# A change to a kernel

A Trainium2 kernel in raw Bass. Each change is traced through the code before it is run; then its result is given, and at the end why.

## The inputs

From the reference program:

~~~python
kernel_name = 'mk_gnn_preln_d4_gnn_r32_9aa2c1'
~~~

The reference program's inputs, by name, type and shape:

~~~text
x: float32 [3125, 256]
src: int32 [50000]
dst: int32 [50000]
edge_attr_5: float32 [50000, 5]
edge_weight: float32 [50000]
L0_gnn_edge_rep: float32 [6250, 256]
L0_gnn_W1: float32 [512, 256]
L0_gnn_g1: float32 [256]
L0_gnn_b1: float32 [256]
L0_gnn_W2a: float32 [256, 512]
L0_gnn_g2a: float32 [512]
L0_gnn_b2a: float32 [512]
L0_gnn_W2b: float32 [512, 256]
L0_gnn_g2b: float32 [256]
L0_gnn_b2b: float32 [256]
L0_gnn_epsilon: float32 []
L1_gnn_lin0_w: float32 [256, 256]
L1_gnn_lin0_b: float32 [256]
L1_gnn_conv_w: float32 [3, 256, 256]
L2_gnn_weight: float32 [256, 256]
L2_gnn_attn_l: float32 [4, 64]
L2_gnn_attn_r: float32 [4, 64]
L3_gnn_W1: float32 [256, 256]
L3_gnn_b1: float32 [256]
L3_gnn_W2: float32 [256, 256]
L3_gnn_b2: float32 [256]
L3_gnn_wa1: float32 [256]
L3_gnn_ba1: float32 [1]
L3_gnn_wa2: float32 [256]
L3_gnn_ba2: float32 [1]
~~~

## The kernel

This version passes the check below. Parts that the changes do not touch are left out, as marked.

~~~python
from contextlib import ExitStack
import concourse.bass as bass
from concourse import mybir
ALU = mybir.AluOpType
ACT = mybir.ActivationFunctionType
F32 = mybir.dt.float32
F32R = mybir.dt.float32r
BF16 = mybir.dt.bfloat16
F16 = mybir.dt.float16
U8 = mybir.dt.uint8
I32 = mybir.dt.int32
AX_X = mybir.AxisListType.X
P = 128
N = 3125
E = 50000
H = 256
NT = -(-N // P)
# ... lines 18 to 22 left out
JH = H // P
NG = 7
NCH = 392
# ... lines 26 to 30 left out
KS = 440
NPASS = KS // 8
KQ = KS // 2
PAT = 17152
assert GRP * NG == NCH and NBAT * 8 == NCH and NPASS * 8 == KS and (NCH * P + NT * (2 * P - 1)) // (2 * P) <= KQ
BN_EPS = 1e-5
SPARE = NP * LD
TINY = 1e-20
HEADS = 4
OC = H // HEADS
XW = H + 2 * HEADS
GROUPS = ((0, 4), (4, 3))
UW = 2 * BLK
RING = 6
ROWS = 4
ALPHA = 0.9
VECS = (("g2a", 4), ("b2a", 4), ("g2b", 2), ("b2b", 2), ("lin0_b", 2), ("ab1", 2), ("wa1", 2))
V0 = {name: sum(n for _, n in VECS[:k]) for k, (name, _) in enumerate(VECS)}
LOADS = 6 + len(VECS) + 2
NPAIR = -(-NT // 2)
OUTT = 8
assert (NT - 1) % OUTT == 0
LG = 5
AHEAD = 1
DRAIN_AT = 3
NSPLIT = NT // LG
SORT_G = -(-NBAT // 3)
P1_G = [i for i in range(NPASS) if (i + 1) * (GRP - SORT_G) // NPASS > i * (GRP - SORT_G) // NPASS]
# ... lines 59 to 65 stand in the diff
    def on(self, ins, by=1):
        ins.then_inc(self.sem, by)
        self.n += by
        return self.n + self.extra
def wait(eng, sem, value):
    if isinstance(value, int) and value <= 0:
        return
    eng.wait_ge(sem, value)
def unit_blocks(gi, h):
    b0, nb = GROUPS[gi]
    return range(b0 + 2 * h, min(b0 + nb, b0 + 2 * h + 2))
def unit_keys(gi, h):
    return [(GROUPS[gi][0], j, b) for j in range(JH) for b in unit_blocks(gi, h)]
def group_keys(gi):
    return unit_keys(gi, 0) + unit_keys(gi, 1)
def psum_plan():
    tg = [(j, g) for g in range(-(-NT // 4)) for j in range(JH)]
    pairs = [(g,) for g in range(-(-NT // 2))]
    dense = [key for gi in range(len(GROUPS)) for key in group_keys(gi)]
    plan = []
    def add(stage, keys, who):
# ... lines 87 to 118 left out
def gnn_kernel(nc, x, src, dst, edge_weight, edge_rep, W1, g1, b1, W2a, g2a, b2a, W2b, g2b, b2b,
# ... lines 120 to 127 left out
    with ExitStack() as ctx:
        def sb(name, shape, dt=F32):
            return ctx.enter_context(nc.sbuf_tensor(name, shape, dt))
        def sem(name):
            return ctx.enter_context(nc.semaphore(name))
        ctx.enter_context(nc.allow_non_contiguous_dma(reason="channel vectors onto partitions"))
# ... lines 134 to 146 left out
        def rounded(name, at, n):
            return nc.alloc_sbuf_tensor_at(name, [P, n], F32R, offset=reg_at + 4 * at)
        def typed(name, at, n, dt):
            return nc.alloc_sbuf_tensor_at(name, [P, n], dt, offset=at)
        def view(at, *dims):
            n = 1
            for d in dims:
                n *= d
            v = reg[:, at:at + n]
            if len(dims) == 1:
                return v
            if len(dims) == 2:
                return v.rearrange("p (a b) -> p a b", a=dims[0])
            return v.rearrange("p (a b c) -> p a b c", a=dims[0], b=dims[1])
        RA, RB, RC, RD, RE, RF = (k * W_ for k in range(6))
        x_nat = view(RA, NT, H)
        g_nat = view(RB, NT, H)
        gT = view(RC, JH, NP)
# ... lines 165 to 173 left out
        assert PAY2 + 16 * NT <= RING * UW and NCH <= 16 * NT <= BLK
# ... lines 175 to 177 left out
        assert NT * NCH <= 4 * LW
        pay2 = ring_t[:, PAY2:PAY2 + NCH]
        hw = [ring_t[:, o:o + 16 * NT].rearrange("p (k f) -> p k f", k=8) for o in (0, PAY2)]
        raw_src = view(RC, 4, P).bitcast(I32)
        raw_dst = view(RC + 4 * P, 4, P).bitcast(I32)
        raw_w = view(RC + 8 * P, 4, P)
        f_src, f_dst, cell_cp = view(RC + 12 * P, 4, P), view(RC + 16 * P, 4, P), view(RC + 20 * P, 4, P)
        q_nat, er_nat, erT = view(RD, NT, H), view(RE, NT, H), view(RF, JH, NP)
        q_low = rounded("q_low", RD, W_)
        en = view(RD, NT, H)
        F0 = RE
        unit_at = F0
        unit_hot = [typed(f"unit_hot{k}", reg_at + 4 * unit_at + 2 * k * 8 * P, 8 * P, BF16) for k in range(2)]
        at = F0 + 8 * P
        hot_s = [typed(f"hot_s{k}", reg_at + 4 * at + 2 * k * BLK, KS, BF16) for k in range(8)]; at += 4 * BLK
        hot_l = [typed(f"hot_l{k}", reg_at + 4 * at + 4 * k * P, 2 * P, BF16) for k in range(8)]; at += 8 * P
        lane, slot = view(at, NCH), view(at + NCH, NCH); at += 2 * NCH
        int_a, int_b = view(at, NCH).bitcast(I32), view(at + NCH, NCH).bitcast(I32); at += 2 * NCH
        mean_row = view(at, H); at += H
        assert at <= F0 + W_
        tmp_s = [view(at + k * KS, KS) for k in range(2)]; at += 2 * KS
        low_sb = typed("low_sb", reg_at + 4 * at, 4 * P, BF16); at += 2 * P
# ... lines 200 to 210 stand in the diff
        zin = [view(F0 + 8 * H + k * 8 * H, 8, H) for k in range(3)]
        hot_d = [view(F0 + k * 8 * P, 8, P) for k in range(2)]
        var_t, mean_t = view(F0, H), view(F0 + H, H)
        uT, h2T, h3T = view(RD, JH, NP), view(RE, 2 * JH, NP), view(RD, JH, NP)
        lhs_at = ((RB, RE), (RB, RC), (RB, RC), (RB, RC), (RB, RE))
        DR = (NB - 1) * BLK
        rows_at = (tuple(RF + DR + k * UW for k in range(ROWS)),) * 4 + (
            (RF + LD, RF + LD + UW, RD + ROWS * UW, RD + (ROWS + 1) * UW),)
        assert DR + ROWS * UW <= W_ and LD + 2 * UW <= W_ and (ROWS + 2) * UW <= W_
        supT, x0T, dinv_row = view(RD, JH, NP), view(RE, JH, NP), view(RF, DR)
        gT2 = view(RF, JH, NP)
        xt_nat, xt_edge = view(RD, NT, XW), view(RD + NT * XW, NT, XW)
        mix = view(RD, NT, H)
        xiT, xj_nat, a1row = view(RD, JH, NP), view(RE, NT, H), view(RF, LD)
        att = [view(RD + k * UW, UW) for k in range(ROWS)]
        outT = view(RC, JH, NP)
        w1 = sb("w1", [P, 2 * JH, H])
        w1_flat = w1[:, :, :].rearrange("p a b -> p (a b)")
        wts_at = -(-nc.sbuf_base // 32) * 32
        wts = sb("wts", [P, 8 * H + 2 * XW + 6 * H + 6 * H])
        def weight(at, a, b):
            return wts[:, at:at + a * b].rearrange("p (a b) -> p a b", a=a)
# ... lines 233 to 248 left out
        t_hi, t_nlo, t_w, t_cell, t_c, t_wc, vals_c, pay1 = [table(k) for k in range(8)]
        dist = [dist0, pay1[:, 0:P]]
        cw4 = typed("cw4", wts_at + 4 * 8 * NCH, 4 * NCH, BF16)[:, :].rearrange("p (c f) -> p c f", f=4)
        assert 10 * NCH <= CONV
# ... lines 253 to 258 left out
        s_low = w1_flat[:, KS:2 * KS]
        ident = sb("ident", [P, P])
        ones = sb("ones", [P, P])
        cols = sb("cols", [P, P])
        prior = sb("prior", [P, P])
        after_p = sb("after_p", [P, P])
        steps = sb("steps", [P, KS], F16)
        absg, nb_row = sb("absg", [P, H]), sb("nb_row", [P, H])
        tile_ix = sb("tile_ix", [P, KQ], I32)
        consts = sb("consts", [P, 16])
        my_row, spare, k_col, t_col, neg_a = (
            consts[:, 0:1], consts[:, 1:1 + NG], consts[:, 8:12], consts[:, 12:16], sb("neg_a", [P, JH]))
        bases = sb("bases", [P, 4, NT])
        base_i = sb("base_i", [P, NT], I32)
        tot = sb("tot", [P, NT])
        acc = sb("acc", [P, 2 * NG])
        fin = sb("fin", [P, 4, NG])
        vec = sb("vec", [P, 24])
        stats = sb("stats", [P, 28, 6])
        mv = sb("mv", [P, NT, 2])
        sc = sb("sc", [P, 4, NT])
        dinv = sb("dinv", [P, NT])
        a2 = sb("a2", [P, NT])
        epsc = sb("epsc", [P, 4])
        i_src, i_dst = base_i, tot[:, :].bitcast(I32)
        el = sb("el", [P, NT, HEADS])
# ... lines 285 to 292 stand in the diff
            "memset_done", "consts_ready", "raw_ready", "x_loaded", "er_loaded", "w_loaded", "w1_loaded")
        g_loaded, w1_signed, zeroed_c, zeroed_w, conv_loaded = names(
            "g_loaded", "w1_signed", "zeroed_c", "zeroed_w", "conv_loaded")
        filled, drained_v, drained_a = names("filled", "drained_v", "drained_a")
        drained = {"V": drained_v, "A": drained_a}
        ln_var, ln_std, ln_scale, ln_out = names("ln_var", "ln_std", "ln_scale", "ln_out")
        centred, tables_stored, cells_ready_cp, cells_stored, raw_cvt = names(
            "centred", "tables_stored", "cells_ready_cp", "cells_stored", "raw_cvt")
        totals_ready, scanned, tables_ready = names("totals_ready", "scanned", "tables_ready")
        hot_ready, sorted_n, low_ready, dist_ready, hw_ready, deg_done = names(
            "hot_ready", "sorted_n", "low_ready", "dist_ready", "hw_ready", "deg_done")
        unit_ready, lanes_ready, q_high_ready, q_ready = names("unit_ready", "lanes_ready", "q_high_ready", "q_ready")
        r_loaded, same_ready, same_tot, cells_ready = names("r_loaded", "same_ready", "same_tot", "cells_ready")
        count_added, weight_added, pool_go = names("count_added", "weight_added", "pool_go")
        tile_col, tile_row, tile_ready = names("tile_col", "tile_row", "tile_ready")
        s_low_ready, s_ix_ready, low_T, low_copied, low_stored = names(
            "s_low_ready", "s_ix_ready", "low_T", "low_copied", "low_stored")
        gathered = [sem(f"gathered{k}") for k in range(8)]
        dr_loaded = [sem(f"dr_loaded{k}") for k in range(2)]
        oT_ready, zq_done, z_ready, sq_ready, z_acc = names("oT_ready", "zq_done", "z_ready", "sq_ready", "z_acc")
        z_stored = [sem(f"z_stored{k}") for k in range(2)]
# ... lines 314 to 332 left out
        def bcast(v, n):
            return v.unsqueeze(2).to_broadcast([v.shape[0], v.shape[1], n])
        def empty_bank(eng, g, also=()):
            eng.wait_ge(filled, g + 1)
            return ps[g % 8]
# ... lines 338 to 352 left out
        lhs_r = {at: rounded(f"lhs_r{at // W_}", at, W_) for at in sorted({at for pair in lhs_at for at in pair})}
        rows_r = {at: rounded(f"rows_r{k}", at, UW) for k, at in enumerate(sorted({at for pair in rows_at for at in pair}))}
        def lhs_split(pi, part):
            return lhs_r[lhs_at[pi][part]][:, :].rearrange("p (t c) -> p t c", c=H)
# ... lines 357 to 393 left out
        block = ctx.enter_context(nc.Block())
        @block.sync
        def _(sp):
            sp.wait_ge(memset_done, 1)
            full = 3 * P * P
            for raw, dram in ((raw_dst, dst), (raw_src, src), (raw_w, edge_weight)):
                sp.dma_start(raw[:, 0:3, :], dram[0:full].rearrange("(b p e) -> p b e", p=P, e=P)).then_inc(raw_ready, 16)
                sp.dma_start(raw[0:ROWS_E - 3 * P, 3, :], dram[full:ROWS_E * P].rearrange("(p e) -> p e", e=P)).then_inc(raw_ready, 16)
                sp.dma_start(raw[ROWS_E - 3 * P:ROWS_E - 3 * P + 1, 3, 0:LAST_E],
                             dram[ROWS_E * P:E].unsqueeze(0)).then_inc(raw_ready, 16)
            for dst_t, dram, s in ((x_nat, x, x_loaded), (er_nat, edge_rep[0:N], er_loaded)):
# ... lines 405 to 407 left out
                if s is x_loaded:
                    sp.dma_start(absg[:, :], g1.unsqueeze(0).to_broadcast([P, H])).then_inc(g_loaded, 16)
                    sp.dma_start(nb_row[:, :], b1.unsqueeze(0).to_broadcast([P, H])).then_inc(g_loaded, 16)
                    sp.dma_start(w1[:, :, :], W1.rearrange("(j p) n -> p j n", p=P)).then_inc(w1_loaded, 16)
            sp.dma_start(epsc[:, 0:1], epsilon.unsqueeze(0).to_broadcast([P, 1])).then_inc(g_loaded, 16)
# ... lines 413 to 415 left out
            wide = zeros.unsqueeze(1).to_broadcast([P, NB, BLK])
# ... lines 417 to 425 left out
            def load_cells(g):
                sp.wait_ge(same_ready, NG * g)
                sp.dma_start(cells_b, cells[g * NG:(g + 1) * NG].rearrange("a e -> (a e)").unsqueeze(0).to_broadcast([P, NG * P])).then_inc(r_loaded, 16)
            def load_low(i):
                if i >= 2:
                    sp.wait_ge(oT_ready, i - 1)
                sp.dma_start(dr[i % 2][:, :], low_rows_d[8 * i:8 * i + 8].rearrange("a e -> (a e)").unsqueeze(0).to_broadcast([P, 8 * P])).then_inc(dr_loaded[i % 2], 16)
            def store_z(s):
                sp.wait_ge(z_ready, 2 * s + 2)
                for q in (2 * s, 2 * s + 1):
                    sp.dma_start(zbuf[:, 2 * q:2 * q + 2, :],
                                 zz[q % 4][:, 0:2 * H].rearrange("p (a c) -> p a c", c=H)).then_inc(z_stored[s % 2], 16)
# ... lines 438 to 448 left out
            sp.wait_ge(z_acc, KQ)
            for i in range(NPASS):
# ... lines 451 to 454 left out
                sp.dma_start(zin[i % 3], zbuf[:, 8 * i:8 * i + 8, :]).then_inc(z_loaded[i % 3], 16)
# ... lines 456 to 469 left out
            sp.wait_ge(cells_ready, GRP)
# ... lines 471 to 484 left out
            sp.dma_start(epsc[:, 1:2], ba1.unsqueeze(0).to_broadcast([P, 1])).then_inc(w_loaded, 16)
            sp.dma_start(epsc[:, 2:3], ba2.unsqueeze(0).to_broadcast([P, 1])).then_inc(w_loaded, 16)
            for pi in range(4):
                stream(pi)
                if pi == 0:
                    sp.wait_ge(filled, number["Q", (12,)] + 1)
                    sp.dma_start(attn[:, 0, :], attn_l.rearrange("h d -> (h d)").unsqueeze(0).to_broadcast([P, H])).then_inc(gat_loaded, 16)
                    sp.dma_start(attn[:, 1, :], attn_r.rearrange("h d -> (h d)").unsqueeze(0).to_broadcast([P, H])).then_inc(gat_loaded, 16)
# ... lines 493 to 499 left out
            sp.dma_start(ab2row, ab2.unsqueeze(0).to_broadcast([P, H])).then_inc(gat_loaded, 16)
            sp.dma_start(wa2row, wa2.unsqueeze(0).to_broadcast([P, H])).then_inc(gat_loaded, 16)
# ... lines 502 to 511 left out
        def _(pool):
            pool.memset(ident[:, :], 0.0).then_inc(consts_ready, 1)
            pool.memset(ones[:, :], 1.0).then_inc(consts_ready, 1)
            pool.wait_ge(consts_ready, 2)
            pool.affine_select(out=ident[:, :], in_=ident[:, :], compare_op=ALU.not_equal, fill=1.0,
                               base=0, pattern=[[-1, P]], channel_multiplier=1).then_inc(consts_ready, 1)
            pool.iota(cols[:, :], [[1, P]], base=0, channel_multiplier=0, allow_small_or_imprecise_dtypes=True).then_inc(consts_ready, 1)
            pool.affine_select(out=prior[:, :], in_=ones[:, :], compare_op=ALU.is_gt, fill=0.0,
                               base=0, pattern=[[-1, P]], channel_multiplier=1).then_inc(consts_ready, 1)
            pool.affine_select(out=after_p[:, :], in_=ones[:, :], compare_op=ALU.is_gt, fill=0.0,
# ... lines 522 to 526 left out
            def add_count(k):
                if k % NG == 0:
                    pool.wait_ge(cells_ready, k // NG + 1)
                    wait(pool, count_added, 16 * k)
# ... lines 531 to 533 left out
            def add_weight(k):
                if k % NG == 0:
                    pool.wait_ge(cells_ready, k // NG + 1)
                    wait(pool, weight_added, 16 * k)
# ... lines 538 to 540 left out
            def gather(k):
                if k >= 8 and k % 2 == 0:
                    pool.wait_ge(z_ready, (k - 8) // 2 + 1)
# ... lines 544 to 558 left out
            add_counts(W_FROM)
            pool.wait_ge(zeroed_w, 16 * (NT + 1))
            while done_c < C_FIRST:
                add_counts(NG)
                add_weights(W_PER)
# ... lines 564 to 570 left out
            while done_c < NE:
                add_counts(NG)
                add_weights(W_MID)
# ... lines 574 to 578 left out
            for ix, dram in ((i_src, src), (i_dst, dst)):
                pool.dma_start(ix[:, 0:NT - 1], dram[0:full].rearrange("(t p) -> p t", p=P)).then_inc(gi_ready, 16)
                pool.dma_start(ix[0:LAST, NT - 1:NT], dram[full:N].unsqueeze(1)).then_inc(gi_ready, 16)
# ... lines 582 to 593 left out
        def _(act):
            act_step = Signal(ctx.enter_context(nc.semaphore("act_step")))
# ... lines 596 to 645 left out
            def load_cells(g):
                if g:
                    act.wait_ge(same_ready, NG * g)
                act.dma_start(cells_b, cells[g * NG:(g + 1) * NG].rearrange("a e -> (a e)").unsqueeze(0).to_broadcast([P, NG * P])).then_inc(r_loaded, 16)
# ... lines 650 to 662 left out
            for i in range(NBAT):
                act.wait_ge(unit_ready, i + 1)
                for c in range(8 * i, 8 * i + 8):
                    wait(act, sorted_n, c - 7)
                    h, u = hot_l[c % 8], unit_hot[i % 2][:, c % 8 * P:(c % 8 + 1) * P]
# ... lines 668 to 675 left out
            for i in range(NPASS):
                for q in range(4 * i, 4 * i + 4):
                    act.wait_ge(z_ready, q + 1)
                    act.activation(zz[q % 4][:, 2 * H:4 * H], zz[q % 4][:, 0:2 * H], ACT.Square).then_inc(sq_ready, 1)
                    for c in (2 * q, 2 * q + 1) if i < NBAT else ():
                        act.activation(dist[c % 2], cols[:, :], ACT.Abs, bias=t_nlo[:, c:c + 1]).then_inc(dist_ready, 1)
                        act.wait_ge(dist_ready, c + 1)
                        wait(act, deg_done, c - 3)
# ... lines 684 to 690 left out
            def high_lhs(pi, s, dest, got):
                act.wait_ge(lhs_in, lhs_step(pi, s))
                act.activation(dest, got, ACT.Copy).then_inc(lhs_high, 1)
            def high_step(pi, s):
                ts = slice(s * LG, (s + 1) * LG)
                got = en if pi == 0 else view(lhs_at[pi][1], NT, H)
                high_lhs(pi, s, lhs_split(pi, 0)[:, ts, :], got[:, ts, :])
# ... lines 698 to 775 left out
        def _(pe):
            def open_bank(g):
# ... lines 778 to 780 left out
                return ps[g % 8]
            def to_T(stage, src_nat, done, base, behind=None):
                for gi in range(-(-NT // 4)):
                    for j in range(JH):
                        bank = open_bank(number[stage, (j, gi)])
                        ts = tiles_of((gi,), 4)
                        for t in ts:
                            if done is not None:
                                pe.wait_ge(done, base + t + 1)
                            m = pe.transpose(bank[:, (t - ts[0]) * P:(t - ts[0] + 1) * P],
                                             src_nat[:, t, j * P:(j + 1) * P], ident[:, :])
# ... lines 792 to 824 left out
            def back(stage, src_T, block_ready=None, tail=None):
                for gi in range(-(-NT // 2)):
# ... lines 827 to 832 left out
                    for t in ts:
                        for j in range(JH):
                            o = (t - ts[0]) * H + j * P
                            m = pe.transpose(bank[:, o:o + P], src_T[:, j, t * P:(t + 1) * P], ident[:, :])
                    m.then_inc(filled, 1)
            def dense(pi):
                name = passes[pi]
                for q in range(pi * PU, (pi + 1) * PU):
# ... lines 841 to 849 left out
                    for j in range(JH):
                        lhs = [lhs_split(pi, part)[:, t, j * P:(j + 1) * P] for part in range(2)]
                        for part, rows in ((0, high), (0, low), (1, high)):
                            for b in blocks:
                                g = number[name, (GROUPS[gi][0], j, b)]
                                first = t == 0 and part == 0 and rows is high
                                last = t == NT - 1 and part == 1
                                bank = open_bank(g) if first else ps[g % 8]
                                c = (b - blocks[0]) * BLK
                                m = pe.matmul(bank[:, 0:BLK], lhs[part], rows[:, c:c + BLK], start=first, stop=last)
# ... lines 860 to 864 left out
            for f, (flat, ready) in enumerate(((f_dst, (raw_cvt, 1)), (f_src, (raw_cvt, 2)), (raw_w, (raw_ready, 16 * 9)))):
                bank = open_bank(number["ix", (f,)])
                pe.wait_ge(*ready)
                for b in range(4):
                    m = pe.transpose(bank[:, b * P:(b + 1) * P], flat[:, b, :], ident[:, :])
                m.then_inc(filled, 1)
            bank = open_bank(number["base", (0,)])
            pe.wait_ge(totals_ready, 1)
            pe.matmul(bank[:, 0:NT], after_p[:, :], tot[:, :], start=True, stop=True)
            pe.matmul(bank[:, 32:32 + NT], ones[:, :], tot[:, :], start=True, stop=True).then_inc(filled, 1)
            pe.wait_ge(er_loaded, 48)
            to_T("erT", er_nat, None, 0)
            pe.wait_ge(w1_signed, 1)
            pe.wait_ge(drained_a, nth[number["erT", (JH - 1, 6)]])
            node_rows("Q", erT, w1, base=JH)
            to_T("hT", g_nat, ln_out, 0)
            pe.wait_ge(drained_a, nth[number["hT", (JH - 1, 6)]])
            node_rows("P", gT, w1)
            for k, nat_t in enumerate((g_nat, q_nat)):
                bank = open_bank(number["mean", (k,)])
                pe.wait_ge(drained_a, nth[number["P" if k == 0 else "Q", (NPAIR - 1,)]])
                for t in range(NT):
                    m = pe.matmul(bank[:, 0:H], ones[:, :], nat_t[:, t, :], start=(t == 0), stop=(t == NT - 1))
                m.then_inc(filled, 1)
# ... lines 889 to 900 stand in the diff
                for c in range(8 * i, 8 * i + 8):
                    pe.wait_ge(lanes_ready, c + 1)
                    pe.wait_ge(hot_ready, c + 1)
                    for f in range(2):
                        m = pe.matmul(sort_bank[f][:, 0:KS], hot_l[c % 8][:, f * P:(f + 1) * P], hot_s[c % 8][:, :],
                                      start=(c == 0), stop=(c == NCH - 1), skip_group_check=True)
                    m.then_inc(sorted_n, 1)
                if i == 0:
                    pe.wait_ge(tile_col, 1)
                    for b in range(2):
                        m = pe.matmul(ps[7][:, b * P:(b + 1) * P], t_col[:, b:b + 1].to_broadcast([P, P]), ident[:, :],
                                      start=True, stop=True)
                    m.then_inc(tile_row, 1)
                if i % 3 == 0:
                    group_totals(i // 3)
            pe.wait_ge(s_low_ready, 1)
            for b, o in enumerate((0, P, 2 * P, KS - P)):
                m = pe.transpose(ps[6][:, b * P:(b + 1) * P], s_low[:, o:o + P], ident[:, :])
            m.then_inc(low_T, 1)
            pe.wait_ge(tile_ready, 1)
            pe.wait_ge(low_copied, 1)
            pe.wait_ge(q_ready, 1)
            q_high = lhs_r[RB][:, :].rearrange("p (t c) -> p t c", c=H)
# ... lines 924 to 937 stand in the diff
                if c % 8 == 0:
                    pe.wait_ge(hw_ready, c // 8 + 1)
                pe.wait_ge(low_ready, c + 1)
                pe.matmul(deg_bank[:, 0:2 * NT], low[c % 4], hw[c // 8 % 2][:, c % 8, :], start=(c == 0), stop=(c == NCH - 1),
                          skip_group_check=True).then_inc(deg_done, 1)
            for i in range(NPASS):
                for q in range(4 * i, 4 * i + 4):
                    add_q(q)
                    if i and i <= NBAT:
                        degrees(2 * q - 8)
# ... lines 948 to 962 stand in the diff
                pe.wait_ge(msg_ready, i + 1)
                for q in range(4 * i, 4 * i + 4):
                    wait(pe, en_added, q - 3)
                    for k in (2 * q, 2 * q + 1):
                        m = pe.matmul(ps[4 + q % 4][:, 0:H], hot_d[i % 2][:, k % 8, :], zin[i % 3][:, k % 8, :],
                                      start=(k % 2 == 0), stop=(k % 2 == 1))
                    m.then_inc(m_sum, 1)
            dense(0)
            pe.wait_ge(w_loaded, 16 * LOADS)
            node_cols("h2", w2a, uT, 2 * JH, JH, block_ready="agg0")
            node_cols("h3", w2b, h2T, JH, 2 * JH, ready=lambda k: (bnn_relu, k + 1))
            pe.wait_ge(bnn_relu, 3 * JH)
            pe.wait_ge(tail0, 1)
            back("back0", h3T)
            to_T("gT1", g_nat, ln_out, NT)
            pe.wait_ge(drained_a, nth[number["gT1", (JH - 1, 6)]])
            node_cols("x0", lin0, gT, JH, JH)
            pe.wait_ge(drained_a, nth[number["x0", (JH - 1, NB - 1)]])
            pe.wait_ge(sup_tail, 1)
            back("x0n", x0T)
            for gi in range(-(-NT // 4)):
                bank = open_bank(number["dinv", (gi,)])
                ts = tiles_of((gi,), 4)
                for t in ts:
                    m = pe.matmul(bank[:, (t - ts[0]) * P:(t - ts[0] + 1) * P],
                                  dinv[:, t:t + 1].to_broadcast([P, P]), ident[:, :], start=True, stop=True)
# ... lines 989 to 1011 left out
            for b in range(NB):
                bank = open_bank(number["a1", (b,)])
                for k in range(JH):
                    pe.wait_ge(xi_ready, k * NB + b + 1)
                    m = pe.matmul(bank[:, 0:BLK], vec[:, V0["wa1"] + k:V0["wa1"] + k + 1].to_broadcast([P, P]),
# ... lines 1017 to 1021 left out
        def _(v):
            step = Signal(ctx.enter_context(nc.semaphore("dve_step")))
            loop_signals = [step]
            def do(ins):
                v.wait_ge(step.sem, step.on(ins))
# ... lines 1027 to 1055 left out
            def add_pairs(stage, pairs):
                for gi in pairs:
                    ts, got = pair_bank(stage, gi)
                    emptied(v.tensor_tensor(x_nat[:, ts, :], x_nat[:, ts, :], got, ALU.add))
# ... lines 1060 to 1079 left out
            do(v.tensor_copy(t_hi, i_hi))
            do(v.scalar_tensor_tensor(t_nlo, t_hi, float(P), t_dst, ALU.mult, ALU.subtract))
# ... lines 1082 to 1092 left out
            spare_n = spare.unsqueeze(1).to_broadcast([P, GRP, NG])
# ... lines 1094 to 1098 left out
            do(v.memset(cw4[:, :, 0:1], 1.0))
            do(v.tensor_copy(cw4[:, :, 1], t_w))
            do(v.tensor_tensor(vals_c, t_w, cw4[:, :, 1], ALU.subtract))
            do(v.tensor_copy(cw4[:, :, 2], vals_c))
            do(v.tensor_tensor(vals_c, vals_c, cw4[:, :, 2], ALU.subtract))
            do(v.tensor_copy(cw4[:, :, 3], vals_c))
            for t in range(NT):
                last = v.tensor_scalar(masks[:, t * NCH:(t + 1) * NCH], t_hi, float(t), None, ALU.is_equal, ALU.add,
# ... lines 1107 to 1111 left out
            do(v.tensor_scalar(sign, absg[:, :], 0.0, None, ALU.is_ge))
            do(v.tensor_scalar(sign, sign, 2.0, -1.0, ALU.mult, ALU.add))
            do(v.tensor_tensor(absg[:, :], absg[:, :], sign, ALU.mult))
            v.wait_ge(w1_loaded, 16)
            v.tensor_tensor(w1[:, :, :], w1[:, :, :], sign.unsqueeze(1).to_broadcast([P, 2 * JH, H]), ALU.mult).then_inc(w1_signed, 1)
# ... lines 1117 to 1123 left out
            do(v.tensor_tensor_scan(chunks_to, ones[:, 0:NT], chunks_n, 0.0, ALU.mult, ALU.add))
# ... lines 1125 to 1129 left out
            do(v.tensor_tensor(begun, k_col.unsqueeze(2).to_broadcast([P, 4, NT]),
                               first.unsqueeze(1).to_broadcast([P, 4, NT]), ALU.is_ge))
            do(v.tensor_reduce(t_col, begun, AX_X, ALU.add))
            v.tensor_scalar(t_col, t_col, -1.0, None, ALU.add).then_inc(tile_col, 1)
            layernorm(0)
            one_n = ones[:, 0:1].to_broadcast([P, NCH])
            for t in range(NT):
                mask_t = masks[:, t * NCH:(t + 1) * NCH]
                do(v.tensor_tensor_scan(scan[t % 2], one_n, mask_t, at_0[:, t:t + 1], ALU.mult, ALU.add))
                last = v.copy_predicated(pos, mask_t, scan[t % 2])
            last.then_inc(scanned, 1)
            v.wait_ge(scanned, 1)
            v.wait_ge(filled, number["erT", (JH - 1, 6)] + 1)
            do(v.tensor_copy(int_a, pos))
            do(v.tensor_scalar(int_b, int_a, P - 1, None, ALU.bitwise_and))
            do(v.tensor_copy(lane, int_b))
            do(v.tensor_scalar(int_a, int_a, 7, None, ALU.arith_shift_right))
            do(v.tensor_copy(slot, int_a))
            def centre(k, nat_t):
                bank = empty_bank(v, number["mean", (k,)])
                v.tensor_scalar(mean_row, bank[:, 0:H], 1.0 / N, None, ALU.mult).then_inc(drained_v, 1)
                after(number["mean", (k,)])
                v.tensor_tensor(nat_t, nat_t, mean_row.unsqueeze(1).to_broadcast([P, NT, H]), ALU.subtract).then_inc(centred, 1)
# ... lines 1153 to 1171 stand in the diff
                v.wait_ge(r_loaded, 16 * (g + 1))
                wait(v, same_tot, g - 1)
                for k in range(NG):
                    o, w, c = k * (k + 1) // 2 * P, (k + 1) * P, g * NG + k
                    v.scalar_tensor_tensor(same[g % 2][:, o:o + w], cells_b[:, 0:w], t_cell[:, c:c + 1], mask[:, NG * P - w:NG * P],
                                           ALU.is_equal, ALU.mult, accum_out=acc[:, g % 2 * NG + k:g % 2 * NG + k + 1]).then_inc(same_ready, 1)
# ... lines 1178 to 1184 stand in the diff
                v.tensor_tensor(vals_w[:, gs], fin[:, 1, :], t_w[:, gs], ALU.add)
                v.tensor_tensor(fin[:, 2, :], t_c[:, gs], fin[:, 0, :], ALU.mult)
                do(v.tensor_tensor(fin[:, 3, :], t_wc[:, gs], fin[:, 0, :], ALU.mult))
                v.tensor_tensor(ix_c[:, gs], fin[:, 2, :], spare, ALU.add)
                v.tensor_tensor(ix_w[:, gs], fin[:, 3, :], spare, ALU.add).then_inc(cells_ready, 1)
            for i in range(NBAT):
                one_hots(i)
                if i % 3 == 0:
                    equal_cells(i // 3)
                if i == 33:
                    v.wait_ge(q_high_ready, 1)
                    v.tensor_tensor(q_low[:, :], q_nat.rearrange("p t c -> p (t c)"), lhs_r[RB][:, :].bitcast(F32), ALU.subtract).then_inc(q_ready, 1)
                if i % 3 == 1:
                    group_cells(i // 3)
            if NBAT % 3 == 1:
                group_cells(SORT_G - 1)
            v.wait_ge(sorted_n, NCH)
            t_int = tmp_s[0].bitcast(I32)
            do(v.tensor_scalar(t_int, sort_bank[0][:, 0:KS].bitcast(I32), 16, None, ALU.logical_shift_right))
            do(v.tensor_scalar(tmp_s[1], t_int, -float(PAT), None, ALU.add))
            do(v.tensor_scalar(tmp_s[0], tmp_s[1], 0.0, float(N + PAT), ALU.is_lt, ALU.mult))
            v.tensor_tensor(s_ix, tmp_s[0], tmp_s[1], ALU.add).then_inc(s_ix_ready, 1)
            v.tensor_scalar(s_low, sort_bank[1][:, 0:KS], -1.0, None, ALU.add).then_inc(s_low_ready, 1)
            v.wait_ge(tile_row, 1)
            v.tensor_copy(tile_ix[0:1, :], ps[7][0:1, 0:KQ]).then_inc(tile_ready, 1)
            v.wait_ge(low_T, 1)
            v.tensor_copy(low_sb[:, :], ps[6][:, :]).then_inc(low_copied, 1)
            v.wait_ge(zeroed_c, 16 * (NT + 1))
            v.wait_ge(zeroed_w, 16 * (NT + 1))
            def destination_T(i):
                v.wait_ge(dr_loaded[i % 2], 16 * (i // 2 + 1))
                wait(v, zq_done, 4 * (i - 1))
                v.tensor_scalar(oT[i % 2][:, :], dr[i % 2][:, :], my_row, None, ALU.is_equal).then_inc(oT_ready, 1)
            def add_z(q):
                for k in (2 * q, 2 * q + 1):
                    v.wait_ge(gathered[k % 8], 16 * (k // 8 + 1))
# ... lines 1221 to 1227 stand in the diff
                if q == 0:
                    v.tensor_copy(zacc, zz[0]).then_inc(z_acc, 1)
                    return
                v.wait_ge(z_acc, q)
                v.tensor_tensor(zacc, zacc, zz[q % 4], ALU.add).then_inc(z_acc, 1)
            destination_T(0)
            for i in range(NPASS):
                if i + 1 < NPASS:
                    destination_T(i + 1)
                if i < NBAT:
                    degree_rows(i)
                for q in range(4 * i, 4 * i + 4):
                    add_z(q)
                    if q:
                        sum_z(q - 1)
                if i in P1_G:
                    g = SORT_G + P1_G.index(i)
                    equal_cells(g)
# ... lines 1246 to 1251 stand in the diff
            do(v.tensor_scalar(mean_t, stat_bank[:, 0:H], 1.0 / E, None, ALU.mult))
            do(v.tensor_tensor(var_t, mean_t, mean_t, ALU.mult))
            do(v.scalar_tensor_tensor(var_t, stat_bank[:, H:2 * H], 1.0 / E, var_t, ALU.mult, ALU.subtract))
            do(max_zero(var_t))
            v.tensor_scalar(var_t, var_t, BN_EPS, None, ALU.add).then_inc(bn_var, 1)
            v.wait_ge(deg_done, NCH)
            do(v.tensor_copy(cnt, deg_bank[:, NT:2 * NT]))
            do(v.tensor_scalar(dinv[:, :], deg_bank[:, 0:NT], 0.0, None, ALU.is_gt))
            do(v.tensor_tensor(sc[:, 2, :], deg_bank[:, 0:NT], dinv[:, :], ALU.mult))
            do(v.tensor_tensor(sc[:, 2, :], sc[:, 2, :], dinv[:, :], ALU.subtract))
            v.tensor_scalar(sc[:, 0, :], sc[:, 2, :], 1.0, None, ALU.add).then_inc(deg_var, 1)
            v.wait_ge(bn_std, 1)
            do(v.reciprocal(var_t, var_t))
            do(v.tensor_tensor(absg[:, :], absg[:, :], var_t, ALU.mult))
            v.tensor_scalar(absg[:, :], absg[:, :], TINY, None, ALU.max).then_inc(abs_a, 1)
            v.wait_ge(abs_a, 1)
# ... lines 1268 to 1285 stand in the diff
            for i in range(NPASS):
                if i + 1 < NPASS:
                    destinations(i + 1)
                    messages(i + 1)
                tiles = [v.value_load(tile_ix[0:1, q:q + 1], min_val=0, max_val=NT - 1) for q in range(4 * i, 4 * i + 4)]
                for q in range(4 * i, 4 * i + 4):
                    v.wait_ge(m_sum, q + 1)
                    wait(v, en_added, q)
                    at_t = en[:, bass.ds(tiles[q % 4], 1), :]
                    v.tensor_tensor(at_t, at_t, ps[4 + q % 4][:, 0:H].unsqueeze(1), ALU.add).then_inc(en_added, 1)
            v.wait_ge(en_added, KQ)
            def low_lhs(pi, s, ts, got):
                v.wait_ge(lhs_high, lhs_step(pi, s))
                v.tensor_tensor(lhs_split(pi, 1)[:, ts, :], got, lhs_split(pi, 0)[:, ts, :].bitcast(F32),
                                ALU.subtract).then_inc(lhs_low, 1)
            def low_step(pi, s):
                ts = slice(s * LG, (s + 1) * LG)
                low_lhs(pi, s, ts, (en if pi == 0 else view(lhs_at[pi][1], NT, H))[:, ts, :])
            def low_pair(pi, gi):
                ts = slice(2 * gi, min(NT, 2 * gi + 2))
                low_lhs(pi, gi, ts, out_pair[gi % 2][:, 0:ts.stop - ts.start, :])
            def edge_new(s):
                for t in range(s * LG, (s + 1) * LG):
                    last = v.scalar_tensor_tensor(en[:, t, :], nb_row[:, :], cnt[:, t:t + 1], en[:, t, :], ALU.mult, ALU.subtract)
                last.then_inc(lhs_in, 1)
            def drain_agg0(gi):
                for key in group_keys(gi):
# ... lines 1313 to 1315 left out
                    emptied(v.scalar_tensor_tensor(uT[:, j, bs], bank[:, 0:BLK], neg_a[:, j:j + 1], gT[:, j, bs],
# ... lines 1317 to 1352 left out
            for gi in range(NPAIR):
                ts, got = pair_bank("x0n", gi)
                do(v.tensor_copy(lhs_split(1, 0)[:, ts, :], got))
                emptied(v.tensor_tensor(lhs_split(1, 1)[:, ts, :], got, lhs_split(1, 0)[:, ts, :].bitcast(F32),
# ... lines 1357 to 1380 left out
            for li in range(3):
# ... lines 1382 to 1385 left out
                for gi in range(NPAIR) if li < 2 else ():
                    ts, got = pair_bank(f"cv{li}", gi)
# ... lines 1388 to 1390 left out
                    emptied(v.scalar_tensor_tensor(pair, got, 0.0, lhs_split(1, 0)[:, ts, :].bitcast(F32), ALU.max, ALU.add))
# ... lines 1392 to 1397 left out
            def last_layer(q):
                for gi in step_pairs(q):
                    ts, got = pair_bank("cv2", gi)
                    pair = out_pair[gi % 2][:, 0:ts.stop - ts.start, :]
                    emptied(v.scalar_tensor_tensor(pair, got, 0.0, lhs_split(1, 0)[:, ts, :].bitcast(F32), ALU.max, ALU.add))
# ... lines 1403 to 1406 left out
            def logits(q):
# ... lines 1408 to 1413 left out
                v.tensor_tensor(al[:, ts, :], al[:, ts, :], bcast(am[:, 0, ts], HEADS), ALU.subtract).then_inc(exp_in, 1)
            def mix_heads(q):
# ... lines 1416 to 1422 left out
                do(v.tensor_tensor(al[:, ts, :], al[:, ts, :], bcast(am[:, 1, ts], HEADS), ALU.mult))
                for hd in range(HEADS):
                    last = v.tensor_tensor(mix[:, ts, hd * OC:(hd + 1) * OC], xt_edge[:, ts, hd * OC:(hd + 1) * OC],
                                           al[:, ts, hd:hd + 1].to_broadcast([P, LG, OC]), ALU.mult)
# ... lines 1427 to 1437 left out
            for s in range(NSPLIT):
                ts = slice(s * LG, (s + 1) * LG)
                for gi in step_pairs(s):
                    pair, got = pair_bank("xj", gi)
                    n = pair.stop - pair.start
                    emptied(v.tensor_tensor(xj_nat[:, pair, :], got, ab2row.unsqueeze(1).to_broadcast([P, n, H]), ALU.add))
# ... lines 1444 to 1505 left out
~~~

## The check

Each version is built for the chip and then run in the instruction-level simulator with its race detector on. The run must end, and the outputs must be finite and agree with the reference within bounds. A version can fail by a data race, a semaphore race, a deadlock, NaN or inf, wrong values, a read of memory that it has not written, or a refusal by the build. The simulator fills memory that was never written with NaN and refuses most reads of bytes that still belong to an earlier tile.

## Change 1, to the kernel above

~~~diff
--- before.py
+++ after.py
@@ -59,7 +59,7 @@
 assert SORT_G + len(P1_G) == GRP
 C_FIRST = 98
 C_PER = 1
-W_FROM, W_PER, W_MID = 42, 4, 2
+W_FROM, W_PER, W_MID = 42, 4, 5
 class Signal:
     def __init__(self, sem):
         self.sem, self.n, self.extra = sem, 0, 0
@@ -200,11 +200,10 @@
         assert at <= F0 + 11264
         gp = view(F0, 8, H)
         zz = [view(F0 + 8 * H + k * 4 * H, 4 * H) for k in range(4)]
-        zacc = view(F0 + 24 * H, 4 * H)
+        zsum = view(F0 + 24 * H, 4 * H)
         dr = [typed(f"dr{k}", reg_at + 4 * (F0 + 32 * H) + 2 * k * 8 * P, 8 * P, BF16) for k in range(2)]
         oT = [rounded(f"oT{k}", F0 + 36 * H + k * 8 * P, 8 * P) for k in range(2)]
-        mask = view(F0 + 44 * H, NG * P)
-        at = F0 + 44 * H + NG * P
+        at = F0 + 44 * H
         low = [view(at + k * P, P) for k in range(4)]
         dist0 = view(at + 4 * P, P)
         assert at + 5 * P <= 6 * W_
@@ -285,8 +284,12 @@
         al = sb("al", [P, NT, HEADS])
         am = sb("am", [P, 2, NT])
         cnt = am[:, 1, :]
-        ps = [ctx.enter_context(nc.psum_tensor(f"ps{k}", [P, 512], F32)) for k in range(8)]
-        deg_bank, tot_bank, stat_bank, sort_bank = ps[0], (ps[1], ps[2]), ps[3], (ps[4], ps[5])
+        banks = ctx.enter_context(nc.psum_tensor("banks", [P, 8 * 512], F32))
+        ps = [banks[:, k * 512:(k + 1) * 512] for k in range(8)]
+        deg_bank, tot_bank, stat_bank, sort_bank = ps[0], ps[1], ps[4], (ps[4], ps[5])
+        mask, cols_ps = banks[:, 2 * 512:2 * 512 + NG * P], banks[:, 2 * 512 + NG * P:4 * 512]
+        nb_ps, zacc = ps[2][:, 0:H], banks[:, 6 * 512:8 * 512]
+        assert NG * P + P == 2 * 512
         def names(*given):
             return [sem(n) for n in given]
         memset_done, consts_ready, raw_ready, x_loaded, er_loaded, w_loaded, w1_loaded = names(
@@ -889,12 +892,12 @@
             pe.wait_ge(drained_v, nth[number["mean", (1,)]])
             def group_totals(g):
                 s = same[g % 2]
-                wait(pe, cells_ready, g - 1)
+                wait(pe, cells_ready, g)
                 pe.wait_ge(same_ready, NG * (g + 1))
                 for y in range(NG):
                     for xk in range(y, NG):
                         o = (xk * (xk + 1) // 2 + y) * P
-                        m = pe.matmul(tot_bank[g % 2][:, 4 * y:4 * y + 4], s[:, o:o + P], cw4[:, g * NG + xk, :],
+                        m = pe.matmul(tot_bank[:, 4 * y:4 * y + 4], s[:, o:o + P], cw4[:, g * NG + xk, :],
                                       start=(xk == y), stop=(xk == NG - 1), skip_group_check=True)
                 m.then_inc(same_tot, 1)
             for i in range(NBAT):
@@ -924,14 +927,14 @@
             q_lo = q_low[:, :].rearrange("p (t c) -> p t c", c=H)
             tiles = [None] * KQ
             def add_q(q):
-                if q >= 4:
-                    pe.wait_ge(z_ready, q - 3)
+                if q >= 2:
+                    pe.wait_ge(z_ready, q - 1)
                 if q % 4 == 0:
                     pe.wait_ge(oT_ready, q // 4 + 1)
                     tiles[q:q + 4] = [pe.value_load(tile_ix[0:1, k:k + 1], min_val=0, max_val=NT - 1) for k in range(q, q + 4)]
                 for k in (2 * q, 2 * q + 1):
                     for part in (q_high, q_lo):
-                        m = pe.matmul(ps[4 + q % 4][:, k % 2 * H:(k % 2 + 1) * H], oT[q // 4 % 2][:, k % 8 * P:(k % 8 + 1) * P],
+                        m = pe.matmul(ps[4 + q % 2][:, k % 2 * H:(k % 2 + 1) * H], oT[q // 4 % 2][:, k % 8 * P:(k % 8 + 1) * P],
                                       part[:, bass.ds(tiles[q], 1), :], start=part is q_high, stop=part is q_lo)
                 m.then_inc(zq_done, 1)
             def degrees(c):
@@ -948,15 +951,15 @@
                         degrees(2 * q - 7)
                 if i in P1_G:
                     group_totals(SORT_G + P1_G.index(i))
-            pe.wait_ge(z_acc, KQ)
+            pe.wait_ge(z_acc, KQ + 1)
             for part in range(2):
                 for k in range(2):
                     o = (2 * part + k) * H
-                    m = pe.matmul(stat_bank[:, part * H:(part + 1) * H], ones[:, :], zacc[:, o:o + H], start=(k == 0), stop=(k == 1))
+                    m = pe.matmul(stat_bank[:, part * H:(part + 1) * H], ones[:, :], zsum[:, o:o + H], start=(k == 0), stop=(k == 1))
             m.then_inc(stat_done, 1)
             pe.wait_ge(abs_a, 1)
             for j in range(JH):
-                m = pe.transpose(tot_bank[0][:, j * P:(j + 1) * P], absg[:, j * P:(j + 1) * P], ident[:, :])
+                m = pe.transpose(ps[5][:, j * P:(j + 1) * P], absg[:, j * P:(j + 1) * P], ident[:, :])
             m.then_inc(a_cols, 1)
             for i in range(NPASS):
                 pe.wait_ge(hotd_ready, i + 1)
@@ -1153,19 +1156,20 @@
                 v.wait_ge(centred, k + 1)
             def one_hots(i):
                 wait(v, lanes_ready, 8 * (i - 1))
-                v.tensor_tensor(unit_hot[i % 2][:, :].rearrange("p (k e) -> p k e", k=8), cols[:, :].unsqueeze(1).to_broadcast([P, 8, P]),
+                v.tensor_tensor(unit_hot[i % 2][:, :].rearrange("p (k e) -> p k e", k=8), cols_ps.unsqueeze(1).to_broadcast([P, 8, P]),
                                 bcast(lane[:, 8 * i:8 * i + 8], P), ALU.is_equal).then_inc(unit_ready, 1)
                 for c in range(8 * i, 8 * i + 8):
                     wait(v, sorted_n, c - 7)
                     v.tensor_scalar(hot_s[c % 8][:, :], steps[:, :], slot[:, c:c + 1], None, ALU.is_equal).then_inc(hot_ready, 1)
             for k, nat_t in enumerate((g_nat, q_nat)):
                 centre(k, nat_t)
+            do(v.tensor_copy(cols_ps, cols[:, :]))
             do(v.memset(mask[:, 0:(NG - 1) * P], 1.0))
             do(v.tensor_copy(mask[:, (NG - 1) * P:NG * P], prior[:, :]))
             def degree_rows(i):
                 wait(v, deg_done, 8 * (i - 1))
                 cs, h = slice(8 * i, 8 * i + 8), hw[i % 2]
-                do(v.tensor_tensor(h[:, :, NT:2 * NT], cols[:, 0:NT].unsqueeze(1).to_broadcast([P, 8, NT]), bcast(t_hi[:, cs], NT),
+                do(v.tensor_tensor(h[:, :, NT:2 * NT], cols_ps[:, 0:NT].unsqueeze(1).to_broadcast([P, 8, NT]), bcast(t_hi[:, cs], NT),
                                    ALU.is_equal))
                 v.tensor_tensor(h[:, :, 0:NT], h[:, :, NT:2 * NT], bcast(t_w[:, cs], NT), ALU.mult).then_inc(hw_ready, 1)
             def equal_cells(g):
@@ -1178,7 +1182,7 @@
             def group_cells(g):
                 v.wait_ge(same_tot, g + 1)
                 gs = slice(g * NG, (g + 1) * NG)
-                got = tot_bank[g % 2][:, 0:4 * NG].rearrange("p (k f) -> p k f", f=4)
+                got = tot_bank[:, 0:4 * NG].rearrange("p (k f) -> p k f", f=4)
                 v.tensor_scalar(vals_c[:, gs], got[:, :, 0], 1.0, None, ALU.add)
                 v.tensor_reduce(fin[:, 1, :], got[:, :, 1:4], AX_X, ALU.add)
                 do(v.tensor_scalar(fin[:, 0, :], acc[:, g % 2 * NG:(g % 2 + 1) * NG], 0.0, None, ALU.is_equal))
@@ -1221,7 +1225,7 @@
                 v.wait_ge(zq_done, q + 1)
                 wait(v, z_stored[q // 2 % 2], 32 * (q // 4))
                 k = 2 * q % 8
-                v.tensor_tensor(zz[q % 4][:, 0:2 * H], ps[4 + q % 4][:, :],
+                v.tensor_tensor(zz[q % 4][:, 0:2 * H], ps[4 + q % 2],
                                 gp[:, k:k + 2, :].rearrange("p a c -> p (a c)"), ALU.add).then_inc(z_ready, 1)
             def sum_z(q):
                 v.wait_ge(sq_ready, q + 1)
@@ -1246,6 +1250,8 @@
                     if g > SORT_G:
                         group_cells(g - 1)
             sum_z(KQ - 1)
+            v.wait_ge(z_acc, KQ)
+            v.tensor_copy(zsum, zacc).then_inc(z_acc, 1)
             v.memset(en, 0.0)
             group_cells(GRP - 1)
             v.wait_ge(stat_done, 1)
@@ -1268,18 +1274,19 @@
             do(v.reciprocal(var_t, absg[:, :]))
             do(v.tensor_tensor(nb_row[:, :], nb_row[:, :], var_t, ALU.mult))
             do(v.tensor_tensor(nb_row[:, :], mean_t, nb_row[:, :], ALU.subtract))
+            do(v.tensor_copy(nb_ps, nb_row[:, :]))
             v.wait_ge(deg_std, 1)
             do(v.reciprocal(sc[:, 2, :], sc[:, 1, :]))
             do(v.tensor_tensor(dinv[:, :], dinv[:, :], sc[:, 2, :], ALU.mult))
             v.wait_ge(a_cols, 1)
-            do(v.tensor_scalar(neg_a[:, :], tot_bank[0][:, 0:H].rearrange("p (j c) -> p j c", j=JH)[:, :, 0], -1.0, None, ALU.mult))
+            do(v.tensor_scalar(neg_a[:, :], ps[5][:, 0:H].rearrange("p (j c) -> p j c", j=JH)[:, :, 0], -1.0, None, ALU.mult))
             def destinations(i):
                 wait(v, m_sum, 4 * (i - 1))
-                v.tensor_tensor(hot_d[i % 2], cols[:, :].unsqueeze(1).to_broadcast([P, 8, P]), bcast(s_low[:, 8 * i:8 * i + 8], P),
+                v.tensor_tensor(hot_d[i % 2], cols_ps.unsqueeze(1).to_broadcast([P, 8, P]), bcast(s_low[:, 8 * i:8 * i + 8], P),
                                 ALU.is_equal).then_inc(hotd_ready, 1)
             def messages(i):
                 v.wait_ge(z_loaded[i % 3], 16 * (i // 3 + 1))
-                v.tensor_tensor(zin[i % 3], zin[i % 3], nb_row[:, :].unsqueeze(1).to_broadcast([P, 8, H]),
+                v.tensor_tensor(zin[i % 3], zin[i % 3], nb_ps.unsqueeze(1).to_broadcast([P, 8, H]),
                                 ALU.max).then_inc(msg_ready, 1)
             destinations(0)
             messages(0)
~~~

### Trace

1. Diff in order.
 - `W_MID` 2→5: pool weight adds in the middle loop.
 - `zacc` at F0+24H becomes `zsum`; `mask` leaves SBUF, so `low` and `dist0` move down by NG*P = 896 columns.
 - One PSUM tensor `banks` [P, 4096]; `ps[k]` are slices of it. `tot_bank` = ps[1] alone, `stat_bank` = ps[4], `mask` = bank 2 plus ps[3][0:384], `cols_ps` = ps[3][384:512], `nb_ps` = ps[2][0:256], `zacc` = banks 6 and 7.
 - `group_totals` waits `cells_ready` g instead of g-1.
 - `add_q` uses ps[4+q%2] and waits `z_ready` q-1.
 - Stat matmuls read `zsum` after `z_acc` KQ+1; the `absg` transpose goes to ps[5].
 - DVE: `cols_ps` copy, one-hots from it, single-bank `group_cells`, two-bank `add_z`, `zsum` copy, `nb_ps` copy, `neg_a` from ps[5], `messages` from `nb_ps`.

2. Does the middle loop let weights pass counts? The first printed loop goes 42→98 counts in 8 trips with 4 weights each: 32 weights. The gather lines are left out. In `while done_c < NE` counts gain 7 and weights 5 in each full trip, so a lead of counts grows over those. `add_weight(k)` still waits `cells_ready` k//NG+1 and `weight_added` 16*k at each group start. This loop follows the earlier pool work, so it withholds no gather. The tail is left out; nothing printed breaks.

3. Do the moved SBUF tiles overlap anything live? Below lies `assert at <= F0 + 11264` for the earlier layout, and 44H = 11264. `low` is now F0+11264..11776 and `dist0` ends at 11904, which is old `mask` space. With RF = F0+6400 they lie at RF+4864..5504. The row slots of pass 0 start at RF+DR and may cover this range. SP waits `cells_ready, GRP` first. The 56th increment needs `same_tot` 56, which PE issues in pass 54; degrees end in pass 49, earlier on PE. Each degree matmul waited `low_ready`, so ACT's use of `dist0` for it is finished too. The old low range lay under row slots in the same way, but the order stands on these waits.

4. Does `zsum` meet `zin[2]`, which is F0+24H..32H? Yes, by address. SP waits `z_acc, KQ` before the loads, and lines 451 to 454 are left out. The old accumulator lay at the same columns and PE read it after `z_acc` KQ, so KQ alone never ordered the third load. If the hidden guard is `stat_done`, it now also follows the copy, because the stat matmuls wait KQ+1. The printed lines cannot settle the guard's name. This stays a small open risk. `zin[0]` and `zin[1]` cover `zz`, whose final read by DVE is the KQ-th accumulation; the copy does not touch `zz`.

5. Are the new operands legal? Each DVE instruction has at most one PSUM tensor input: `cols_ps` with `lane`, `t_hi` or `s_low`; `mask` with `cells_b`; `zacc` with `zz`; `ps` with `gp`; `nb_ps` with `zin`. PSUM writes are all fp32. The mask (896 columns) and `zacc` (1024) cross banks. The Trainium skill's page "Advanced Engine Details and Errata" says one instruction may read several PSUM banks; it does not say so of writes, but a VectorE access pattern runs on along the partition into the next bank, as measured for both reads and writes in "SBUF — State Buffer". Matmul outputs stay inside one bank: ps[4] or ps[5] with 256 columns, tot with 28. The total is 16 KiB per partition, as before.

6. Who holds banks 2 and 3 when `cols_ps` and `mask` are first written? `centre(1)` waits for the second mean bank's fill. PE waited `drained_a` for the last P before mean 0 and the last Q before mean 1, so ACT's drains are behind. Then PE uses banks 4 and 5 (sort), 7 (tile row), 6 (`low_T`), 1 and 0. None is 2 or 3. The copies are wrapped in `do`, so the first `one_hots` reads written bytes.

7. `tot_bank` alone: group g overwrites what `group_cells(g-1)` reads. PE now waits `cells_ready` g, and that increment follows a `do` after both bank reads. g=0: no wait. Sort, g=1, batch 3: DVE ran `group_cells(0)` at batch 1. g=16, batch 48: `group_cells(15)` ran at batch 46. g=17: `group_cells(16)` comes after the sort loop. g=18 in the pass loop: PE already waits `same_ready` NG*19, so `equal_cells(18)` is done; DVE's next call is `group_cells(17)`, needing `same_tot` 18, given earlier. g=55, pass 54: `group_cells(54)` follows `equal_cells(55)` likewise. No cycle arises.

8. Two q banks: q=0,1 overwrite the sort banks. DVE read sort_bank[0] in a `do`, and `s_low_ready` covers sort_bank[1]; PE waited for it. q=2 writes ps[4] and waits `z_ready` 1, the read of q=0. q=219 waits 218, so q=217's read of ps[5] is done.
 Does the shorter lead starve ACT? At q, ACT holds `z_ready` q+1 and with c=2q+1 needs `deg_done` 2q-2, whose chunk 2q-3 follows `add_q(q+2)`. That needs `z_ready` q+1, which is already met. For q=4i+2 and q=4i+3 PE must first leave the pass's `group_totals`. DVE reaches `group_cells` after `sum_z(4i+2)`, which needs ACT past q=4i+1, hence `deg_done` 8i; chunk 8i-1 runs at q=4i+3, before `group_totals`. That closes it as well. `destination_T(i+1)` needs `zq_done` 4i, and the last of those waits only `z_ready` 4i-2.

9. `zacc` in banks 6 and 7: PE's last earlier uses are `tile_row` and `low_T`, both read by DVE before the first `sum_z`. `add_q` no longer touches them. After q=219, `v.wait_ge(z_acc, KQ)` precedes the copy, and its increment gives KQ+1 = 221. PE waits for exactly that, then later writes banks 6 and 7 with messages. DVE issues the copy before `group_cells(55)`, so no wait is circular. All `z_acc` increments are DVE's, one by one.

10. ps[4] for stats: q=218 was read, since `z_acc` 221 implies all `z_ready`. DVE reads it in `do`s before `bn_var`. ps[5] takes the transposes after `abs_a`, and `neg_a` reads it in a `do` before `destinations(0)`. PE's message q=0 into ps[4] waits `hotd_ready` and `msg_ready`, both later.

11. `nb_ps` overwrites mask columns 0..255. The last mask read, `equal_cells(55)`, ended before `same_tot` 56 could arrive. `cols_ps` sits at ps[3][384:512], disjoint. `nb_ps` is copied after the final `nb_row` under `do`. `dense(0)` may reuse banks 2 and 3, but PE has waited `hotd_ready` and `msg_ready` for pass 54, whose instructions are the last readers. `edge_new` reads `nb_row` in SBUF.

12. No certain fault is found. The riskiest new access is `zsum` under `zin[2]`, whose SP guard is unseen; next is the single `tot_bank`, closed by `wait(pe, cells_ready, g)`. The two-bank q buffer closes with `pe.wait_ge(z_ready, q - 1)`. The forecast is a pass, with small doubt over the hidden load guard and the builder's view of the 16 KiB PSUM tensor.

Verdict before the run: it passes the check (chance of passing: 85 in 100).

### Result

The version passed the check. It also gave the right result on a Trainium2 chip.

## Why change 1 passed

A near version failed with a data race:

~~~text
PsumBankConflict: PSUM bank conflict (core 0): PE WRITE(banks) and the earlier DVE READ(banks) both use PSUM bank 1, partitions 0-31, and nothing orders them: the earlier instruction is DVE instruction #255 and engine PE is only synchronized with DVE instructions through #254.
Prior Instruction I-29833 : DVE TensorTensor wait:S[lanes_ready]>=24 out=[dt.bfloat16@unit_hot0_54_set:[[1024, 128], [1, 1024]]] in=[dt.float32@banks_set+640:[[4096, 128], [0, 8], [1, 128]], dt.float32@reg_set+29472:[[38400, 128], [1, 8], [0, 128]]] op=AluOpType.is_equal  update:S[unit_ready]++1
[cut]
~~~

From that version to this one:

~~~diff
--- before.py
+++ after.py
@@ -287,6 +287,8 @@
         banks = ctx.enter_context(nc.psum_tensor("banks", [P, 8 * 512], F32))
         ps = [banks[:, k * 512:(k + 1) * 512] for k in range(8)]
-        deg_bank, tot_bank, stat_bank, sort_bank = ps[0], (ps[0][:, 64:], ps[1]), ps[4], (ps[4], ps[5])
-        cols_ps, mask, nb_ps, zacc = ps[1][:, P:2 * P], banks[:, 2 * 512:2 * 512 + NG * P], ps[2][:, 0:H], banks[:, 6 * 512:8 * 512]
+        deg_bank, tot_bank, stat_bank, sort_bank = ps[0], ps[1], ps[4], (ps[4], ps[5])
+        mask, cols_ps = banks[:, 2 * 512:2 * 512 + NG * P], banks[:, 2 * 512 + NG * P:4 * 512]
+        nb_ps, zacc = ps[2][:, 0:H], banks[:, 6 * 512:8 * 512]
+        assert NG * P + P == 2 * 512
         def names(*given):
             return [sem(n) for n in given]
@@ -891,10 +893,10 @@
             def group_totals(g):
                 s = same[g % 2]
-                wait(pe, cells_ready, g - 1)
+                wait(pe, cells_ready, g)
                 pe.wait_ge(same_ready, NG * (g + 1))
                 for y in range(NG):
                     for xk in range(y, NG):
                         o = (xk * (xk + 1) // 2 + y) * P
-                        m = pe.matmul(tot_bank[g % 2][:, 4 * y:4 * y + 4], s[:, o:o + P], cw4[:, g * NG + xk, :],
+                        m = pe.matmul(tot_bank[:, 4 * y:4 * y + 4], s[:, o:o + P], cw4[:, g * NG + xk, :],
                                       start=(xk == y), stop=(xk == NG - 1), skip_group_check=True)
                 m.then_inc(same_tot, 1)
@@ -1181,5 +1183,5 @@
                 v.wait_ge(same_tot, g + 1)
                 gs = slice(g * NG, (g + 1) * NG)
-                got = tot_bank[g % 2][:, 0:4 * NG].rearrange("p (k f) -> p k f", f=4)
+                got = tot_bank[:, 0:4 * NG].rearrange("p (k f) -> p k f", f=4)
                 v.tensor_scalar(vals_c[:, gs], got[:, :, 0], 1.0, None, ALU.add)
                 v.tensor_reduce(fin[:, 1, :], got[:, :, 1:4], AX_X, ALU.add)
~~~

The easiest place to break is the constant column pattern moved into PSUM. DVE reads `cols_ps` in every `one_hots(i)`, and no wait orders the next batch's read against PE's group totals of the batch before. Here `tot_bank` is `ps[1]` alone. `cols_ps` starts at `2 * 512 + NG * P` = 1920, so it fills bank 3's last 128 columns, and `mask` takes the rest of banks 2 and 3. PE writes neither bank in the sort or pass loops.

The near version had `tot_bank` as `(ps[0][:, 64:], ps[1])` and `cols_ps` as `ps[1][:, P:2 * P]`. The DVE read named is `banks_set+640`, which is 512 + 128 in bank 1. Its `lanes_ready` >= 24 makes it `one_hots(4)`. The PE write is likely `group_totals(1)`, issued in batch 3 into `tot_bank[1]`. That waits for `same_ready` 14, raised before `one_hots(4)`, which agrees with PE being synchronized only through #254. Columns 0..27 and 128..255 are disjoint, yet the bank is shared.

The deciding rule is in the message and in the skill's PSUM page: two engines collide by bank and quadrant, not address. With a single totals bank, `wait(pe, cells_ready, g)` orders each overwrite after `group_cells(g-1)` has read.

The trace in hindsight. The forecast was right. Steps 6 and 7 decided it: banks 2 and 3 are absent from PE's list, and the single totals bank is ordered by `cells_ready` g. Step 2 rested partly on the left-out gather and loop tail, and step 3 on unseen `stream` lines. Step 4 left the guard between the `zsum` read and `zin[2]` open, because the lines before that load are left out. The check found no race there in this version; the chip's right result alone would not prove the order. The pass also settles step 12's doubt about the builder accepting the 16 KiB PSUM tensor.

To carry over. When a long-lived constant is moved from SBUF into PSUM, list for its whole lifetime every bank that another engine reads or writes, and require a different bank or quadrant, or a wait, for each pair, even where the columns are disjoint.
